# A change to a kernel

A Trainium2 kernel in raw Bass. Each change is traced through the code before it is run; then its result is given, and at the end why.

## The inputs

The reference program's inputs, by name, type and shape:

~~~text
L0_attn_x: float32 [8, 512, 128]
L0_attn_Wq: float32 [128, 128]
L0_attn_bq: float32 [128]
L0_attn_Wk: float32 [128, 128]
L0_attn_bk: float32 [128]
L0_attn_Wv: float32 [128, 128]
L0_attn_bv: float32 [128]
L0_attn_Wo: float32 [128, 128]
L0_attn_bo: float32 [128]
L0_attn_head_mask: float32 [16]
L0_ffn_Wfc_s: float32 [128, 512]
L0_ffn_bfc_s: float32 [512]
L0_ffn_Wproj_s: float32 [512, 128]
L0_ffn_bproj_s: float32 [128]
L0_ffn_Wr: float32 [128, 8]
L0_ffn_Wfc: float32 [8, 128, 512]
L0_ffn_bfc: float32 [8, 512]
L0_ffn_Wproj: float32 [8, 512, 128]
L0_ffn_bproj: float32 [8, 128]
~~~

## The kernel

This version passes the check below. Parts that the changes do not touch are left out, as marked.

~~~python
import struct
import concourse.bass as bass
from concourse import mybir
from contextlib import ExitStack
B, S, C = 8, 512, 128
H, D = 16, 8
J = 4
HG = H // J
P = 128
NT = S // P
PARTS = 3
PR = PARTS * D
# ... lines 13 to 15 left out
SH = 96
E, F = 8, 512
# ... lines 18 to 20 left out
TWO_MINUS_ONES = struct.unpack("f", struct.pack("I", 0xBF80BF80))[0]
# ... lines 22 to 25 left out
TH = TR // P
TILES = K2 * B * S // TR + E - 1
REGION = B * S + TR
ROW = C + 1
DEEP = 4
# ... lines 31 to 36 left out
def block_kernel(nc, x, WqT, WkT, WvT, WoT, bq, bk, bv, bo, head_mask, W1, b1, W2, b2, Wr, ident, iota8,
                 tri, region_at, row_ids, dump_ids, thresholds, tri8, tile_ids, tile_slots, region_row, out):
    f32, bf16, u32 = mybir.dt.float32, mybir.dt.bfloat16, mybir.dt.uint32
# ... lines 40 to 45 left out
    with ctx:
        def sb(name, shape, dt=f32):
            return ctx.enter_context(nc.sbuf_tensor(name, shape, dt))
        def sem(name):
            return ctx.enter_context(nc.semaphore(name))
        wq_sb, wk_sb, wv_sb = sb("wq_sb", [P, C]), sb("wk_sb", [P, C]), sb("wv_sb", [P, C])
        wo_sb = sb("wo_sb", [P, C])
        bq_sb, bk_sb = sb("bq_sb", [P, 1]), sb("bk_sb", [P, 1])
        bv_sb, bo_sb = sb("bv_sb", [P, C]), sb("bo_sb", [P, C])
        mask_sb = sb("mask_sb", [P, 1])
# ... lines 56 to 59 left out
        id_sb, id_bf = sb("id_sb", [P, P]), sb("id_bf", [P, P], bf16)
        iota_sb = sb("iota_sb", [P, E])
        neg_half, e_const = sb("neg_half", [P, B * NT]), sb("e_const", [P, B * NT])
        x_sb = sb("x_sb", [P, B * NT, C])
        stats = sb("stats", [P, B * NT, 6])
        mean, mean_d = sb("mean", [P, B * NT]), sb("mean_d", [P, B * NT])
        dev, mean_d2 = sb("dev", [P, B * NT]), sb("mean_d2", [P, B * NT])
        quarter, mean_d2q = sb("quarter", [P, NT]), sb("mean_d2q", [P, NT])
        neg_mean, neg_shift = sb("neg_mean", [P, NT]), sb("neg_shift", [P, NT])
# ... lines 69 to 74 stand in the diff
        v_all = sb("v_all", [P, B, NT, C])
        q_op = [sb(f"q_op{g}", [P, J, S], bf16) for g in range(HG)]
        k_op = [sb(f"k_op{g}", [P, J, S], bf16) for g in range(HG)]
        v_op = sb("v_op", [P, HG, NT, J, 32])
# ... lines 79 to 84 left out
        o_all = sb("o_all", [P, S // 32, HG, D])
# ... lines 86 to 89 left out
        top_i = sb("top_i", [P, NT, 8], u32)
# ... lines 91 to 93 left out
        dump_sb = sb("dump_sb", [P, K2 * E, TH, 1], u32)
        fill_sb = sb("fill_sb", [P, E, TH, ROW])
# ... lines 96 to 113 left out
        parts = probs.rearrange("p i j s -> p (i j s)").bitcast(bf16)[:, 0:DEEP * 2 * PARTS * S]
        parts = parts.rearrange("p (u w k s) -> p u w k s", u=DEEP, w=2, k=PARTS)
        at = [0]
        def place(rows, *shape):
# ... lines 118 to 138 left out
        ps = ctx.enter_context(nc.psum_tensor("ps", [P, 8, 512], f32))
        s_w1st, s_wom = sem("first_weights_loaded"), sem("wo_masked")
        s_apc = sem("projection_copied")
        s_wo, s_x, s_w, s_wffn = sem("wo_loaded"), [sem("x_loaded0"), sem("x_loaded1")], sem("weights_loaded"), sem("ffn_weights_loaded")
        s_const, s_idbf, s_pad = sem("constants_set"), sem("id_bf_set"), sem("padding_set")
        s_st, s_ve, s_rstd = sem("ln_steps"), sem("ln_var_eps"), sem("ln_rstd")
        s_xn, s_xnTp, s_xnT = sem("xn_ready"), sem("xnT_in_psum"), sem("xnT_ready")
        s_qp, s_kp, s_vp = sem("q_in_psum"), sem("k_in_psum"), sem("v_in_psum")
        s_qk32, s_hi, s_rest = sem("qk32_ready"), sem("first_parts_ready"), sem("rest_ready")
        s_mid, s_lo, s_v, s_scr = sem("second_parts_ready"), sem("third_parts_ready"), sem("v_stored"), [sem(f"scratch_stored{u}") for u in range(DEEP)]
# ... lines 149 to 153 left out
        s_vop, s_pv = sem("v_op_ready"), sem("pv_key_tiles_done")
# ... lines 155 to 158 left out
        s_fillrows, s_sl, s_yn, s_bn = sem("filling_rows_set"), sem("slot_sums"), sem("y_ready"), sem("ln2_begun")
# ... lines 160 to 163 left out
        s_put, s_fill, s_route = sem("slots_written"), sem("filling_written"), sem("routing_constants")
# ... lines 165 to 173 left out
        def wait(eng, s, n):
            if not (isinstance(n, int) and n <= 0):
                eng.wait_ge(s, n)
        def pairs(eng, body):
            with eng.Fori(0, B // 2 - 1) as it:
                body(it * 2, 0)
                body(it * 2 + 1, 1)
            body(B - 2, 0)
            body(B - 1, 1)
        def sequences(body):
            for b in range(B):
                body(b)
# ... lines 186 to 195 stand in the diff
        MX_STEP, YT_STEP = 7, 11
        AP_STEP = -10
        ROUTER_STEP, LOGITS_STEP = 0, 18
        ROUTER_PAIRS = (1, 2, 3, 4, 5)
        RANKS_AT, RANKS_STEP = 13, 31
        PUT_STEPS = (2, 5, 8, 11, 14, 17, 20, 23)
# ... lines 202 to 207 stand in the diff
            return J if isinstance(b, int) and b == B - 1 and hg >= HG - 2 else 2
        N_MAT = 4
        L2 = 9
        N_PAD = 5 + HG
        HALF_OUT = 16
# ... lines 213 to 215 left out
        ORDER = [("shared" if c == "s" else "routed", int(b)) for c, b in "r0 s4 r1 r4 s5 r5 r6 s6 r7 s7".split()]
        block = ctx.enter_context(nc.Block())
        @block.sync
        def _(sp):
            by_tile = x.rearrange("(n p) c -> p n c", p=P)
            first, others = TILE_PARTS
            sp.dma_start(x_sb[:, first, :], by_tile[:, first, :]).then_inc(s_x[0], 16)
            for dst, src in ((id_sb, ident), (wq_sb, WqT), (wk_sb, WkT)):
                sp.dma_start(dst[:, :], src).then_inc(s_w1st, 16)
            for dst, src in ((bq_sb, bq), (bk_sb, bk)):
                sp.dma_start(dst[:, :], src.rearrange("(c o) -> c o", o=1)).then_inc(s_w1st, 16)
            sp.dma_start(wv_sb[:, :], WvT).then_inc(s_w1st, 16)
            sp.dma_start(x_sb[:, others, :], by_tile[:, others, :]).then_inc(s_x[1], 16)
            for dst, src in ((bv_sb, bv), (bo_sb, bo)):
                sp.dma_start(dst[:, :], src.partition_broadcast(P)).then_inc(s_w, 16)
            sp.dma_start(iota_sb[:, :], iota8).then_inc(s_w, 16)
            sp.dma_start(mask_sb[:, :], head_mask.rearrange("(c o) -> c o", o=1)).then_inc(s_w, 16)
            sp.dma_start(wr_sb[:, :], Wr).then_inc(s_w, 16)
            for j in range(J):
                src = WoT.rearrange("(g j d) n -> j g d n", g=HG, j=J)[j]
                sp.dma_start(wo_sb[32 * j:32 * j + 32, :], src).then_inc(s_wo, 16)
            for dst, src in ((tri_f, tri), (reg_f, region_at), (thr_sb, thresholds), (tid_sb, tile_ids), (regr_sb, region_row), (tslot_sb, tile_slots)):
                sp.dma_start(dst[:, :], src).then_inc(s_route, 16)
            sp.dma_start(tri8_sb[:, :, :], tri8).then_inc(s_route, 16)
            sp.dma_start(ids_sb[:, :, :], row_ids.rearrange("(n p) k -> p n k", p=P)).then_inc(s_route, 16)
            sp.dma_start(dump_sb[:, :, :, :], dump_ids).then_inc(s_route, 16)
            def store_parts(b, u):
                sp.wait_ge(s_mid, 2 * b + 2)
# ... lines 244 to 246 left out
                sp.dma_start(to_q, parts[:, u, 0, :, :]).then_inc(s_scr[u], 16)
                sp.dma_start(to_k[:, 0:PARTS, :], parts[:, u, 1, :, :]).then_inc(s_scr[u], 16)
                sp.dma_start(to_k[:, PARTS:K_PARTS, :], parts[:, u, 1, 0:K_PARTS - PARTS, :]).then_inc(s_scr[u], 16)
            def load_group(b, hg):
                wait(sp, s_sb, (b * HG + hg - HG + 1) * (J * NT))
                for r in range(PARTS):
                    for scr, op, first in ((q_scr, q_op, 0), (k_scr, k_op, D * r)):
                        src = scr[b, :, :].rearrange("(x h) t -> x h t", h=H)[first:first + PR, J * hg:J * (hg + 1), :]
                        sp.dma_start(op[hg][PR * r:PR * (r + 1), :, :], src).then_inc(s_ld[hg], 16)
            def load_shift(b, hg):
                g = b * HG + hg
                sp.wait_ge(s_mxT, g + 1)
                for a in range(SHIFTS):
                    n = J * NT
                    sp.dma_start(q_op[hg][SH + a:SH + a + 1, :, :].rearrange("o j (n t) -> o (j n) t", t=P),
# ... lines 262 to 277 stand in the diff
                to = slots[E * REGION + TR * n:E * REGION + TR * (n + 1), :].rearrange("(h p) c -> p h c", p=P)
                sp.dma_start(to[:, :, 0:C], zero_sb[:, :, :]).then_inc(s_fill, 16)
                with nc.allow_non_contiguous_dma(reason="row numbers"):
                    sp.dma_start(to[:, :, C:ROW].bitcast(u32), dump_sb[:, E + n, :, :]).then_inc(s_fill, 16)
# ... lines 282 to 288 left out
            def feed(b):
                first, last = isinstance(b, int) and b == 0, isinstance(b, int) and b == B - 1
                for hg in range(HG):
                    if hg == 0:
                        load_group(b, HG - 1)
                    elif not last:
# ... lines 295 to 303 left out
            sp.wait_ge(s_fillrows, 1)
            pad_regs = [sp.alloc_register(f"pad{e}") for e in range(E)]
            sp.load(pad_regs, pad_row[0:1, :])
            for e in range(E):
                at = sp.snap(pad_regs[e], min_val=0, max_val=E * REGION - TR)
                sp.dma_start(slots[bass.ds(at, TR), :].rearrange("(h p) c -> p h c", p=P), fill_sb[:, e, :, :]).then_inc(s_fill, 16)
# ... lines 310 to 315 left out
            def load_tiles(it, n=RING):
                sp.load(row_regs, tab_row[0:1, bass.ds(it * RING, RING)])
                for u in range(n):
# ... lines 319 to 322 left out
                    sp.dma_start(y_tile[:, u, :, :], slots[bass.ds(at, TR), :].rearrange("(h p) c -> p h c", p=P)).then_inc(s_yl[u], 16)
# ... lines 324 to 334 left out
            for b in range(B):
# ... lines 336 to 341 left out
                sp.dma_start(out.rearrange("(n p) c -> p n c", p=P)[:, NT * b:NT * (b + 1), :],
                             x_sb[:, NT * b:NT * (b + 1), :]).then_inc(s_out, 16)
# ... lines 344 to 352 stand in the diff
                nc.gpsimd.tensor_tensor(rstd[:, some], var_eps[:, some], neg_half[:, some], ALU.pow).then_inc(s_rstd, 1)
            def third_parts(b):
                for w in range(2):
                    pool.wait_ge(s_mid, 2 * b + w + 1)
                    nc.gpsimd.tensor_tensor(parts[:, b % DEEP, w, 2, :], rest[:, b % 2, w, :], parts[:, b % DEEP, w, 1, :],
# ... lines 358 to 393 stand in the diff
                pool.wait_ge(s_st, (B // 2) * 7 + b + 1)
                wait(pool, s_yn, b)
                nc.gpsimd.tensor_tensor(mean_d[:, some], even[:, :, 1], odd[:, :, 1], ALU.subtract).then_inc(s_l2, 1)
                nc.gpsimd.tensor_tensor(mean[:, some], even[:, :, 1], odd[:, :, 1], ALU.add).then_inc(s_l2, 1)
                nc.gpsimd.tensor_tensor(dev[:, some], even[:, :, 2], odd[:, :, 2], ALU.add).then_inc(s_l2, 1)
                pool.wait_ge(s_l2, n + 3)
                nc.gpsimd.tensor_tensor(mean_d2[:, some], mean_d[:, some], mean_d[:, some], ALU.mult).then_inc(s_l2, 1)
                nc.gpsimd.tensor_scalar(neg_mean[:, :], mean[:, some], -0.5, None, ALU.mult).then_inc(s_l2, 1)
                nc.gpsimd.tensor_scalar(dev[:, some], dev[:, some], 1.0 / C, EPS, ALU.mult, ALU.add).then_inc(s_l2, 1)
                pool.wait_ge(s_l2, n + 6)
                nc.gpsimd.tensor_tensor(mean_d2q[:, :], mean_d2[:, some], quarter[:, :], ALU.mult).then_inc(s_l2, 1)
                pool.wait_ge(s_l2, n + 7)
                nc.gpsimd.tensor_tensor(var_eps[:, some], mean_d2q[:, :], dev[:, some], ALU.add).then_inc(s_l2, 1)
# ... lines 407 to 409 left out
                nc.gpsimd.tensor_tensor(neg_shift[:, :], neg_mean[:, :], rstd[:, some], ALU.mult).then_inc(s_scale, 1)
# ... lines 411 to 418 left out
            def max_split(g):
                m = mx[:, g % 2, :]
                pool.wait_ge(s_max, (g + 1) * (J * NT // 2))
                wait(pool, s_mxTp, g)
                nc.gpsimd.tensor_copy(mx_parts[:, 0:J * NT], m).then_inc(s_ms, 1)
                pool.wait_ge(s_ms, g + 1)
                nc.gpsimd.tensor_tensor(mx_parts[:, J * NT:2 * J * NT], m, mx_parts[:, 0:J * NT], ALU.subtract).then_inc(s_msp, 1)
            def y_row_ids(b):
                wait(pool, s_put, b * (16 * NC))
                nc.gpsimd.tensor_copy(y2[:, :, :, C].bitcast(u32), ids_sb[:, NT * b:NT * (b + 1), :]).then_inc(s_y, 1)
            def residual(b):
# ... lines 430 to 432 left out
                sl = x_sb[:, b * NT:(b + 1) * NT, :]
                nc.gpsimd.tensor_tensor(sl, sl, projected[:, :].rearrange("p (n c) -> p n c", c=C), ALU.add).then_inc(s_x2, 1)
            def count_rows(b):
                pool.wait_ge(s_ch, b + 1)
                nc.gpsimd.tensor_tensor(sum4[:, :, :], chosen[:, 0:NC // 2, :], chosen[:, NC // 2:NC, :], ALU.add).then_inc(s_sum, 1)
                nc.gpsimd.tensor_tensor(l_diff[:, b * NT:(b + 1) * NT], top8[:, :, 1], top8[:, :, 0], ALU.subtract).then_inc(s_gd, 1)
                pool.wait_ge(s_sum, 2 * b + 1)
                nc.gpsimd.tensor_tensor(sum2[:, :, :], sum4[:, 0:2, :], sum4[:, 2:4, :], ALU.add).then_inc(s_sum, 1)
                pool.wait_ge(s_sum, 2 * b + 2)
                pool.wait_ge(s_cn, (b + 1) * Q)
                nc.gpsimd.tensor_tensor(seq_n[:, :], sum2[:, 0, :], sum2[:, 1, :], ALU.add).then_inc(s_cn, 1)
            def find_slots(b):
                pool.wait_ge(s_cn, (b + 1) * Q + 1)
                pool.wait_ge(s_rk, b + 1)
                nc.gpsimd.tensor_tensor(run_bf[:, :], run_bf[:, :], seq_n[:, :], ALU.add).then_inc(s_cn, 1)
                pool.wait_ge(s_rkc, b + 1)
                nc.gpsimd.tensor_tensor(at_f[:, :, :], at_f[:, :, :], chosen[:, :, :], ALU.mult).then_inc(s_at, 1)
                pool.wait_ge(s_at, 4 * b + 1)
                nc.gpsimd.tensor_tensor(at4[:, :, :], at_f[:, :, 0:E // 2], at_f[:, :, E // 2:E], ALU.add).then_inc(s_at, 1)
                pool.wait_ge(s_at, 4 * b + 2)
                nc.gpsimd.tensor_tensor(at2[:, :, :], at4[:, :, 0:2], at4[:, :, 2:4], ALU.add).then_inc(s_at, 1)
                pool.wait_ge(s_at, 4 * b + 3)
                nc.gpsimd.tensor_tensor(slot_f[:, :], at2[:, :, 0], at2[:, :, 1], ALU.add).then_inc(s_at, 1)
                pool.wait_ge(s_at, 4 * b + 4)
                nc.gpsimd.tensor_copy(slot_u[:, :], slot_f[:, :]).then_inc(s_slot, 1)
            def put_rows(b, i, k):
                if i == 0 and k == 0:
                    pool.wait_ge(s_y, b + 1)
                    pool.wait_ge(s_slot, b + 1)
# ... lines 462 to 486 stand in the diff
                        max_split(g + 2)
                    if n == NC - 1 and b > 0:
# ... lines 489 to 492 left out
                max_split(g + 3)
# ... lines 494 to 497 left out
                if not last:
                    gather_v(b + 1, 0)
                    gather_v(b + 1, 1)
                    max_split(g + 4)
# ... lines 502 to 512 left out
            nc.gpsimd.tensor_tensor(l_exp[:, :], e_const[:, :], l_diff[:, :], ALU.pow).then_inc(s_ge, 1)
# ... lines 514 to 519 left out
            with pool.Fori(0, TILES // TQ) as it:
                for v in range(TQ):
                    put_results(it * TQ + v, v)
# ... lines 523 to 526 left out
            for n, b in enumerate(BY_POOL):
                some, r = slice(NT * b, NT * (b + 1)), r_seq[b]
                gates = top_p[:, :, some].rearrange("p k n -> p n k").unsqueeze(3).to_broadcast([P, NT, K2, C])
                pool.wait_ge(s_rl[b], 16)
                nc.gpsimd.tensor_tensor(r, r, gates, ALU.mult).then_inc(s_partp, 1)
                pool.wait_ge(s_partp, 2 * n + 1)
                nc.gpsimd.tensor_tensor(r[:, :, 0, :], r[:, :, 0, :], r[:, :, 1, :], ALU.add).then_inc(s_partp, 1)
                pool.wait_ge(s_partp, 2 * n + 2)
                nc.gpsimd.tensor_tensor(x_sb[:, some, :], x_sb[:, some, :], r[:, :, 0, :], ALU.add).then_inc(s_finp, 1)
# ... lines 536 to 569 stand in the diff
                    wait(act, s_put, b * (16 * NC))
                    wait(act, s_yTp, b)
                    act.sem_inc(s_nb, 1)
                last = nc.scalar.activation(y2[:, i, :, 0:C], x_sb[:, e_tile(b, i), :].unsqueeze(1).to_broadcast([P, K2, C]),
                                            ACT.Identity, bias=neg_shift[:, i:i + 1], scale=rstd[:, i:i + 1])
                if i == NT - 1:
                    last.then_inc(s_yn, 1)
            def copy_yT(b):
                act.wait_ge(s_yTp, b + 1)
                act.wait_ge(s_vop, (b + 1) * HG)
                nc.scalar.activation(yT[:, b, :], ps[:, BK_M, :], ACT.Copy).then_inc(s_yT, 1)
            def copy_logits(b):
                act.wait_ge(s_lgp, b + 1)
                wait(act, s_rt, b * R)
                nc.scalar.activation(logits[:, :, :], ps[:, BK_M, 0:NT * E].rearrange("p (n e) -> p n e", e=E), ACT.Copy).then_inc(s_lgc, 1)
            def copy_ranks(b):
                act.wait_ge(s_rk, b + 1)
                wait(act, s_slot, b)
                nc.scalar.activation(at_f[:, :, :], ps[:, BK_M, 0:NC * E].rearrange("p (c e) -> p c e", e=E), ACT.Copy).then_inc(s_rkc, 1)
            def copy_projection(b):
                act.wait_ge(s_ap, b + 1)
                wait(act, s_x2, b)
                nc.scalar.activation(projected[:, :], ps[:, BK_M, :], ACT.Copy).then_inc(s_apc, 1)
            def max_out(b, hg):
                g = b * HG + hg
                act.wait_ge(s_mxTp, g + 1)
                if hg >= 2:
                    act.wait_ge(s_sh[hg - 2], (b + 1) * (16 * SHIFTS))
                else:
# ... lines 599 to 604 stand in the diff
                    g = b * HG + hg
                    for i in range(NT):
                        wait(act, s_pv, (g - 1) * NT + i + 1)
                        for j in range(J):
                            n = g * (J * NT) + i * J + j
                            act.wait_ge(s_sb, n + 1)
                            nc.scalar.activation(probs[:, i, j, :], ps[:, BK_S + j % key_banks(b, hg), :],
                                                 ACT.Exp, scale=float(D) ** -0.5).then_inc(s_exp, 1)
                            if i * J + j == MX_STEP:
                                if hg < HG - 1:
                                    max_out(b, hg + 1)
                                elif not last_b:
# ... lines 617 to 629 left out
            def gelus(b):
                par = b % 2
                for c in range(FC):
# ... lines 633 to 635 left out
                    nc.scalar.activation(hid[:, par, c, :], ps[:, UP0 + c, :], ACT.Gelu_apprx_tanh,
                                         bias=b1_sb[:, E, c:c + 1]).then_inc(s_gelu, 1)
# ... lines 638 to 644 left out
            def tile_gelus(t, v):
                par = v % 2
                act.wait_ge(s_w1c, t + 1)
                for c in range(FC):
# ... lines 649 to 652 left out
                    nc.scalar.activation(hid_tile[:, par, c, :], ps[:, BK_TU + 2 * par + c // 2, TR * (c % 2):TR * (c % 2 + 1)],
                                         ACT.Gelu_apprx_tanh, bias=b1_cur[:, v, c:c + 1]).then_inc(s_th, 1)
            for u in range(RING):
                tile_gelus(u, u % TQ)
            with act.Fori(1, TILES // RING) as it:
                for u in range(RING):
                    tile_gelus(it * RING + u, u % TQ)
            for t in range(TILES // RING * RING, TILES):
                tile_gelus(t, t % TQ)
            act.wait_ge(s_tdn, TILES)
            for b in range(EARLY, B):
                gelus(b)
# ... lines 665 to 670 stand in the diff
                    dve.wait_ge(steps, at)
                    nc.vector.tensor_tensor(mean_d[:, some], even[:, :, 1], odd[:, :, 1], ALU.subtract).then_inc(steps, 1)
                    nc.vector.tensor_tensor(mean[:, some], even[:, :, 1], odd[:, :, 1], ALU.add).then_inc(steps, 1)
                    nc.vector.tensor_tensor(dev[:, some], even[:, :, 2], odd[:, :, 2], ALU.add).then_inc(steps, 1)
                elif part == 1:
                    dve.wait_ge(steps, at + 3)
                    nc.vector.tensor_tensor(mean_d2[:, some], mean_d[:, some], mean_d[:, some], ALU.mult).then_inc(steps, 1)
                    nc.vector.tensor_scalar(mean[:, some], mean[:, some], 0.5, None, ALU.mult).then_inc(steps, 1)
                    nc.vector.tensor_scalar(dev[:, some], dev[:, some], 1.0 / C, EPS, ALU.mult, ALU.add).then_inc(steps, 1)
                else:
                    dve.wait_ge(steps, at + 6)
                    nc.vector.scalar_tensor_tensor(out=var_eps[:, some], in0=mean_d2[:, some], scalar=0.25, in1=dev[:, some],
                                                   op0=ALU.mult, op1=ALU.add).then_inc(s_ve, 1)
            def ln1(n):
                some = slice(2 * NT * n, 2 * NT * (n + 1))
                if n < 2:
                    dve.wait_ge(s_x[n], 16)
                for t in range(some.start, some.stop):
                    last = nc.vector.bn_stats(stats[:, t, :], x_sb[:, t, :])
                last.then_inc(s_st, 1)
                for part in range(3):
                    moments(some, s_st, 7 * n + 1, part)
            def normalise(b, par):
                dve.wait_ge(s_rstd, b // 2 + 1)
                wait(dve, s_xnTp, b - 1)
                for i in range(NT):
                    t = e_tile(b, i)
# ... lines 698 to 734 stand in the diff
                if p == 0:
                    wait(dve, s_msp, g - 1)
                bank = BK_A + 2 * (p % 2)
                nc.vector.reduce_max(mx[:, slot % 2, 2 * p:2 * p + 2], ps[:, bank:bank + 2, :], AX.X).then_inc(s_max, 1)
            def out_norm(b, pair, step):
                n = b * (HG // 2) + pair
# ... lines 741 to 745 left out
                elif step == 1:
                    dve.wait_ge(s_ot, n + 1)
                    nc.vector.reciprocal(o_rec[:, :, :], both[:, :, :, 0]).then_inc(s_orec, 1)
                elif step == 2:
# ... lines 750 to 752 left out
                    nc.vector.tensor_tensor(o_all[:, :, 2 * pair:2 * pair + 2, :], both[:, :, :, 1:1 + D],
                                            o_rec[:, :, :].unsqueeze(3).to_broadcast([P, S // 32, 2, D]),
                                            ALU.mult).then_inc(s_onrm, 1)
# ... lines 756 to 759 left out
            def residual(b):
                dve.wait_ge(s_xbo, B)
                dve.wait_ge(s_ap, b + 1)
                sl = x_sb[:, b * NT:(b + 1) * NT, :]
                nc.vector.tensor_tensor(sl, ps[:, BK_M, :].rearrange("p (n c) -> p n c", c=C), sl, ALU.add).then_inc(s_x2, 1)
# ... lines 765 to 798 left out
            def slot_step(b, step):
                if step == 0:
                    dve.wait_ge(s_rk, b + 1)
                    nc.vector.tensor_tensor(at_f[:, :, :], ps[:, BK_M, 0:NC * E].rearrange("p (c e) -> p c e", e=E),
                                            chosen[:, :, :], ALU.mult).then_inc(s_sl, 1)
# ... lines 804 to 807 left out
            def count_step(b, step):
                if step == 0:
                    dve.wait_ge(s_ch, b + 1)
                    dve.wait_ge(s_cn, (b + 1) * Q)
                    nc.vector.reduce_sum(seq_n[:, :], chosen[:, :, :].rearrange("p c e -> p e c"), AX.X).then_inc(s_cn, 1)
                else:
# ... lines 814 to 823 stand in the diff
            nc.vector.memset(ones_bf[:, :], 1.0).then_inc(s_tab, 1)
            nc.vector.memset(tab_e[:, :], 0).then_inc(s_tab, 1)
            nc.vector.memset(run_bf[:, :], 0.0).then_inc(s_cn, Q)
            dve.wait_ge(s_tab, N_MAT)
            dve.wait_ge(s_cn, Q)
            def attend(b):
                first, last = isinstance(b, int) and b == 0, isinstance(b, int) and b == B - 1
                for hg in range(HG):
                    g = b * HG + hg
                    ahead = not last or hg < HG - 2
                    for p in range(PAIRS):
                        if ahead:
                            row_max(g + 2, p, hg)
                        if 3 <= p < 7 and hg == 2:
                            out_norm(b, 0, p - 3)
                        elif 3 <= p < 7 and hg == 0 and not first:
# ... lines 840 to 854 left out
            nc.vector.tensor_tensor(l_diff[:, (B - 1) * NT:B * NT], top8[:, :, 1], top8[:, :, 0], ALU.subtract).then_inc(s_gd, 1)
            def add_shared(b):
                dve.wait_ge(s_dn, b + 1)
                sl = x_sb[:, NT * b:NT * (b + 1), :]
                nc.vector.tensor_tensor(sl, ps[:, DN0 + b % 2, :].rearrange("p (n c) -> p n c", c=C), sl, ALU.add).then_inc(s_mix, 1)
# ... lines 860 to 946 left out
            nc.vector.tensor_scalar(l_sum[:, :], l_exp[:, :], 1.0, None, ALU.add).then_inc(s_gate, 1)
# ... lines 948 to 950 left out
            nc.vector.tensor_tensor(top_p[:, 1, :], l_exp[:, :], top_p[:, 0, :], ALU.mult).then_inc(s_gate, 1)
            dve.wait_ge(s_gate, 3)
            def combine(b, n):
# ... lines 954 to 956 left out
                for k in range(K2):
                    if k:
                        dve.wait_ge(s_part, n + 1)
                    for t in range(NT * b, NT * (b + 1)):
                        last = nc.vector.scalar_tensor_tensor(
                            out=x_sb[:, t, :], in0=r_seq[b][:, t % NT, k, :], scalar=top_p[:, k, t:t + 1],
                            in1=x_sb[:, t, :], op0=ALU.mult, op1=ALU.add)
# ... lines 964 to 969 left out
                        dve.wait_ge(s_fin, BY_DVE.index(b) + 1)
                    add_shared(b)
# ... lines 972 to 1004 stand in the diff
                    pe.wait_ge(s_ld[hg], (b + 1) * (16 * N_LD))
                if a % 2 == 0:
                    wait(pe, s_max, (b * HG + hg) * (J * NT // 2) + a // 2 - 1)
                for c in QUARTERS:
                    last = nc.tensor.matmul(ps[c, BK_A + a % 4, :], q_op[hg][0:SH, j, P * i + c.start:P * i + c.stop],
                                            k_op[hg][0:SH, j, :], start=True, stop=True)
                if a % 2:
                    last.then_inc(s_sa, 1)
            def key_scores(b, hg, i, j):
# ... lines 1014 to 1018 left out
                elif i > 0 or hg == HG - 1:
# ... lines 1020 to 1029 left out
            def pv(b, hg, i, half):
                g = b * HG + hg
                cols = slice(S // 2 * half, S // 2 * (half + 1))
                if half == 0:
                    pe.wait_ge(s_exp, g * (J * NT) + (i + 1) * J)
                    if i == 0:
                        if hg % 2 == 0:
                            wait(pe, s_ot, g // 2)
                        pe.wait_ge(s_vop, g + 1)
# ... lines 1039 to 1044 left out
            def max_rows(b, hg):
                g = b * HG + hg
                pe.wait_ge(s_msp, g + 1)
                wait(pe, s_mxT, g)
                if hg == 2:
                    wait(pe, s_apc, b)
                if hg == 0 and not (isinstance(b, int) and b < 2):
                    pe.wait_ge(s_lgc, b - 1)
                if hg == 1 and not (isinstance(b, int) and b < 2):
                    pe.wait_ge(s_rkc, b - 1)
                nc.tensor.matmul(ps[0:SHIFTS * J * NT, BK_M, 0:P], mx_parts[:, 0:SHIFTS * J * NT], id_bf[:, :],
                                 start=True, stop=True).then_inc(s_mxTp, 1)
            def project_out(b, i):
                if i == 0:
                    pe.wait_ge(s_wom, 1)
# ... lines 1060 to 1085 left out
            def ranks(b):
                pe.wait_ge(s_ch, b + 1)
                pe.wait_ge(s_cn, (b + 1) * Q)
                last_mx = NG if isinstance(b, int) and b >= B - 2 else (b + 2) * HG + 1
# ... lines 1090 to 1094 left out
                    nc.tensor.matmul(ps[:, BK_M, E * d:n], ones_bf[:, :],
                                     chosen[:, 0:NC - d, :].rearrange("p c e -> p (c e)"), start=False, stop=False)
                every = ps[:, BK_M, 0:n].rearrange("p (c e) -> p c e", e=E)
# ... lines 1098 to 1112 stand in the diff
                for hg in range(HG):
                    for s in range(J * NT):
                        key_scores(b, hg, s // J, s % J)
                        for a in ROW_TILES[s % J]:
                            if hg < HG - 2:
                                row_scores(b, hg + 2, s // J * J + a)
                            elif not last_b:
                                row_scores(b + 1, hg - 2, s // J * J + a)
                        if s == MX_STEP:
                            if hg < HG - 1:
                                max_rows(b, hg + 1)
                            elif not last_b:
                                max_rows(b + 1, 0)
# ... lines 1126 to 1183 left out
            def tile_T(it, u):
                t = it * RING + u
                par = u % 2
# ... lines 1187 to 1191 left out
            def tile_up(t, v):
                par = v % 2
# ... lines 1194 to 1202 left out
            def tile_down(t, v):
                par = v % 2
# ... lines 1205 to 1276 left out
~~~

## The check

Each version is built for the chip and then run in the instruction-level simulator with its race detector on. The run must end, and the outputs must be finite and agree with the reference within bounds. A version can fail by a data race, a semaphore race, a deadlock, NaN or inf, wrong values, a read of memory that it has not written, or a refusal by the build. The simulator fills memory that was never written with NaN and refuses most reads of bytes that still belong to an earlier tile.

## Change 1, to the kernel above

~~~diff
--- before.py
+++ after.py
@@ -69,6 +69,7 @@
         var_eps, rstd = sb("var_eps", [P, B * NT]), sb("rstd", [P, B * NT])
         xn = sb("xn", [P, 2, NT, C])
         xnT = sb("xnT", [P, 2, S])
+        warm = sb("warm", [P, 1])
         qk32 = sb("qk32", [P, 2, 2, S])
         rest = sb("rest", [P, 2, 2, S])
         route_sb = sb("route_sb", [P, NT * K2 * ROW + E * B * S // TR + E * E + K2 * TABLE * E])
@@ -186,10 +187,11 @@
         N_W1ST, N_W = 6, 5
         TILE_PARTS = (slice(0, 2 * NT), slice(2 * NT, B * NT))
         N_WFFN = 2 * NE + 2
-        N_SCR = 3
+        N_SCR, N_CONST = 3, 3 * HG
         N_ROUTE = 9
         N_LD = 6
-        XNT_ACT = (1, 2, 3)
+        ROWS_FROM, ROWS_EACH, MX_AT = 3, ((2,), (1, 1, 1), (1, 1, 1), (1, 1, 1), (1, 1, 1)), 10
+        BK_X = 0
         UP0, DN0 = 0, 4
         BK_TT, BK_TU, BK_TD = 0, 2, 6
         BK_S, BK_A, BK_O, BK_M = 0, 2, 6, 7
@@ -202,6 +204,15 @@
         ROW_TILES = ((0, 1), (), (2, 3), ())
         PV_SLOTS = ((11, 12, 13, 15, 17, 19, 21, 23), (9, 11, 13, 15, 17, 19, 21, 23))
         R, Q = 4, 2
+        def q_bank(b):
+            return 2 + b % 2 if b < ROWS_FROM else 1
+        def k_bank(b):
+            return 4 + b % 2 if b < ROWS_FROM else 6
+        def first_rows(b, place):
+            if b < ROWS_FROM or place >= len(ROWS_EACH[b - ROWS_FROM]):
+                return range(0)
+            n = sum(sum(each) for each in ROWS_EACH[:b - ROWS_FROM]) + sum(ROWS_EACH[b - ROWS_FROM][:place])
+            return range(n, n + ROWS_EACH[b - ROWS_FROM][place])
         def e_tile(b, i):
             return b * NT + i
         def key_banks(b, hg):
@@ -262,16 +273,16 @@
                                  mxT[n * a:n * (a + 1), hg % 2, :]).then_inc(s_sh[hg], 16)
             for b in range(B):
                 store_parts(b, b % DEEP)
-                if b == DEEP - 1:
-                    sp.wait_ge(s_const, 3 * HG)
+                if b == 0:
+                    sp.wait_ge(s_const, N_CONST)
                     sp.wait_ge(s_scr[0], 16 * N_SCR)
                     load_group(0, 0)
-                elif b == DEEP + 1:
-                    load_group(0, 1)
-            load_group(0, 2)
+                elif b < 3:
+                    load_group(0, b)
+                elif b == B - 2:
+                    load_shift(0, 0)
             for u in range(DEEP):
                 sp.wait_ge(s_scr[u], (B // DEEP) * (16 * N_SCR))
-            load_shift(0, 0)
             sp.wait_ge(s_route, 16 * N_ROUTE)
             sp.wait_ge(s_pad, N_PAD)
             for n in range(E):
@@ -344,9 +355,6 @@
             sp.wait_ge(s_out, 16 * B)
         @block.gpsimd
         def _(pool):
-            def zero_scores(hg):
-                for op in (q_op, k_op):
-                    nc.gpsimd.memset(op[hg][:, :, :].bitcast(f32), 0.0).then_inc(s_const, 1)
             def ln1_rstd(n):
                 some = slice(2 * NT * n, 2 * NT * (n + 1))
                 pool.wait_ge(s_ve, n + 1)
@@ -358,36 +366,27 @@
                                             ALU.subtract).then_inc(s_lo, 1)
             nc.gpsimd.memset(neg_half[:, :], -0.5).then_inc(s_pad, 1)
             for hg in range(HG - 1):
-                zero_scores(hg)
+                nc.gpsimd.memset(q_op[hg][:, :, :].bitcast(f32), 0.0).then_inc(s_const, 1)
+                nc.gpsimd.memset(k_op[hg][0:SH, :, :].bitcast(f32), 0.0).then_inc(s_const, 1)
             pool.wait_ge(s_pad, 1)
-            pool.wait_ge(s_const, 2 * (HG - 1))
             ln1_rstd(0)
-            zero_scores(HG - 1)
+            pool.wait_ge(s_xn, 2)
             nc.gpsimd.memset(v_op[:, :, :, :, :], 0.0).then_inc(s_pad, 1)
             ln1_rstd(1)
-            pool.wait_ge(s_const, 2 * HG)
-            pool.wait_ge(s_pad, 2)
-            pool.wait_ge(s_rstd, 2)
-            for hg in range(HG):
-                nc.gpsimd.memset(k_op[hg][SH:P, :, :].bitcast(f32), TWO_MINUS_ONES).then_inc(s_const, 1)
-            pool.wait_ge(s_const, 3 * HG)
+            third_parts(0)
             ln1_rstd(2)
-            third_parts(0)
             third_parts(1)
             ln1_rstd(3)
+            pool.wait_ge(s_pad, 2)
             for hg in range(HG):
                 nc.gpsimd.memset(v_op[:, hg, :, :, HALF_OUT * (hg % 2):HALF_OUT * (hg % 2) + 1], 1.0).then_inc(s_pad, 1)
-            nc.gpsimd.memset(fill_sb[:, :, :, 0:C], 0.0).then_inc(s_pad, 1)
-            nc.gpsimd.memset(e_const[:, :], 2.718281828459045).then_inc(s_pad, 1)
-            nc.gpsimd.memset(quarter[:, :], 0.25).then_inc(s_pad, 1)
-            pool.wait_ge(s_pad, N_PAD)
-            for b in range(2, B):
+            for b in range(2, B - 2):
                 third_parts(b)
-            pool.wait_ge(s_v, B)
             def gather_v(b, hg):
                 wait(pool, s_pv, NT * (b * HG + hg - HG + 1))
                 src = v_all[:, b, :, J * D * hg:J * D * (hg + 1)].rearrange("p n (j d) -> p n j d", j=J)
-                nc.gpsimd.tensor_copy(v_op[:, hg, :, :, HALF_OUT * (hg % 2) + 1:HALF_OUT * (hg % 2) + 1 + D], src).then_inc(s_vop, 1)
+                bias = bv_sb[:, J * D * hg:J * D * (hg + 1)].rearrange("p (j d) -> p j d", j=J).unsqueeze(1).to_broadcast([P, NT, J, D])
+                nc.gpsimd.tensor_tensor(v_op[:, hg, :, :, HALF_OUT * (hg % 2) + 1:HALF_OUT * (hg % 2) + 1 + D], src, bias, ALU.add).then_inc(s_vop, 1)
             def ln2_scales(b):
                 some, n = slice(0, NT), b * L2
                 even, odd = stats[:, some, 0:3], stats[:, some, 3:6]
@@ -462,25 +461,39 @@
                     pool.sem_inc(s_go, 1)
                 nc.gpsimd.indirect_dma_start(slots, bass.IndirectOffsetOnAxis(slot_u[:, K2 * i + k:K2 * i + k + 1], 0),
                                              y2[:, i, k, :], None).then_inc(s_put, 16)
+            max_split(0)
+            for b in range(B - 2, B):
+                third_parts(b)
+            pool.wait_ge(s_v, B)
+            pool.wait_ge(s_w, 16 * N_W)
+            pool.wait_ge(s_pad, 2 + HG)
             gather_v(0, 0)
             gather_v(0, 1)
-            max_split(0)
-            pool.wait_ge(s_wo, 16 * J)
-            pool.wait_ge(s_w, 16 * N_W)
-            nc.gpsimd.tensor_scalar(wo_sb[:, :], wo_sb[:, :], mask_sb[:, 0:1], None, ALU.mult).then_inc(s_wom, 1)
-            pool.wait_ge(s_xn, B)
-            with pool.Fori(0, B) as b:
-                sl = x_sb[:, bass.ds(b * NT, NT), :]
+            def add_bias(b):
+                if b == 0:
+                    pool.wait_ge(s_xn, B)
+                sl = x_sb[:, b * NT:(b + 1) * NT, :]
                 nc.gpsimd.tensor_tensor(sl, sl, bo_sb[:, :].unsqueeze(1).to_broadcast([P, NT, C]), ALU.add).then_inc(s_xbo, 1)
-            pool.wait_ge(s_route, 16 * N_ROUTE)
-            nc.gpsimd.tensor_copy(fill_sb[:, :, :, C:ROW].bitcast(u32), dump_sb[:, 0:E, :, :]).then_inc(s_fillrows, 1)
+            def prepare_tables():
+                nc.gpsimd.memset(fill_sb[:, :, :, 0:C], 0.0).then_inc(s_pad, 1)
+                nc.gpsimd.memset(e_const[:, :], 2.718281828459045).then_inc(s_pad, 1)
+                nc.gpsimd.memset(quarter[:, :], 0.25).then_inc(s_pad, 1)
+                pool.wait_ge(s_pad, N_PAD)
+                pool.wait_ge(s_wo, 16 * J)
+                nc.gpsimd.tensor_scalar(wo_sb[:, :], wo_sb[:, :], mask_sb[:, 0:1], None, ALU.mult).then_inc(s_wom, 1)
+                pool.wait_ge(s_route, 16 * N_ROUTE)
+                nc.gpsimd.tensor_copy(fill_sb[:, :, :, C:ROW].bitcast(u32), dump_sb[:, 0:E, :, :]).then_inc(s_fillrows, 1)
             def route_step(b, n):
                 pool.wait_ge(s_exp, b * HG * J * NT + PUT_STEPS[n] + 1)
                 put_rows(b - 2, n // K2, n % K2)
             def gather_and_route(b):
                 g, last = b * HG, b == B - 1
                 max_split(g + 1)
+                if b == 0:
+                    prepare_tables()
                 for n in range(NC):
+                    if b == 0:
+                        add_bias(n)
                     if n == NC // 2:
                         gather_v(b, 2)
                     if PUT_STEPS[n] > J * NT > PUT_STEPS[n - 1]:
@@ -536,34 +549,31 @@
         @block.scalar
         def _(act):
             act.wait_ge(s_w1st, 16 * N_W1ST)
-            def copy_xnT(b, par):
+            nc.scalar.activation(warm[:, :], bq_sb[:, :], ACT.Exp)
+            def copy_xnT(b):
                 act.wait_ge(s_xnTp, b + 1)
                 wait(act, s_vp, b - 1)
-                nc.scalar.activation(xnT[:, par, :], ps[:, par, :], ACT.Copy).then_inc(s_xnT, 1)
-            def first_parts(b, par, u, it):
-                for w, (ready, bias) in enumerate(((s_qp, bq_sb), (s_kp, bk_sb))):
-                    act.wait_ge(ready, b + 1)
-                    wait(act, s_rest, 2 * (b - 2) + w + 1)
-                    nc.scalar.activation(qk32[:, par, w, :], ps[:, 2 + 2 * w + par, :], ACT.Identity,
-                                         bias=bias[:, 0:1]).then_inc(s_qk32, 1)
-                    act.wait_ge(s_qk32, 2 * b + w + 1)
-                    wait(act, s_scr[u], it * (16 * N_SCR))
-                    nc.scalar.activation(parts[:, u, w, 0, :], qk32[:, par, w, :], ACT.Copy).then_inc(s_hi, 1)
-            def second_parts(b, par, u):
-                for w in range(2):
-                    act.wait_ge(s_rest, 2 * b + w + 1)
-                    nc.scalar.activation(parts[:, u, w, 1, :], rest[:, par, w, :], ACT.Copy).then_inc(s_mid, 1)
-            def split(b, par, u, it):
-                first_parts(b, par, u, it)
-                if b + 1 in XNT_ACT:
-                    copy_xnT(b + 1, 1 - par)
-                if not (isinstance(b, int) and b == 0):
-                    second_parts(b - 1, 1 - par, (u - 1) % DEEP)
-            for u in range(DEEP):
-                split(u, u % 2, u, 0)
-            for u in range(DEEP):
-                split(B - DEEP + u, u % 2, u, 1)
-            second_parts(B - 1, 1, DEEP - 1)
+                nc.scalar.activation(xnT[:, b % 2, :], ps[:, BK_X, :], ACT.Copy).then_inc(s_xnT, 1)
+            def first_part(b, w):
+                ready, bias, bank = ((s_qp, bq_sb, q_bank(b)), (s_kp, bk_sb, k_bank(b)))[w]
+                act.wait_ge(ready, b + 1)
+                wait(act, s_scr[b % DEEP], b // DEEP * (16 * N_SCR))
+                nc.scalar.activation(parts[:, b % DEEP, w, 0, :], ps[:, bank, :], ACT.Identity, bias=bias[:, 0:1]).then_inc(s_hi, 1)
+            def second_part(b, w):
+                act.wait_ge(s_rest, 2 * b + w + 1)
+                nc.scalar.activation(parts[:, b % DEEP, w, 1, :], rest[:, b % 2, w, :], ACT.Copy).then_inc(s_mid, 1)
+            def store_v(b):
+                act.wait_ge(s_vp, b + 1)
+                nc.scalar.activation(v_all[:, b, :, :], ps[:, BK_X, :].rearrange("p (n c) -> p n c", c=C), ACT.Copy).then_inc(s_v, 1)
+            copy_xnT(0)
+            for b in range(B):
+                first_part(b, 0)
+                if b + 1 < B:
+                    copy_xnT(b + 1)
+                first_part(b, 1)
+                store_v(b)
+                second_part(b, 0)
+                second_part(b, 1)
             def ln2_normalise(b, i):
                 if i == 0:
                     act.wait_ge(s_scale, b + 1)
@@ -599,6 +609,8 @@
                     wait(act, s_sh[hg + 2], b * (16 * SHIFTS))
                 nc.scalar.activation(mxT[:, hg % 2, :], ps[0:SHIFTS * J * NT, BK_M, 0:P], ACT.Copy).then_inc(s_mxT, 1)
             max_out(0, 0)
+            for u in range(DEEP):
+                act.wait_ge(s_scr[u], (B // DEEP) * (16 * N_SCR))
             def exps(b):
                 first, last_b = isinstance(b, int) and b == 0, isinstance(b, int) and b == B - 1
                 for hg in range(HG):
@@ -665,6 +677,10 @@
         @block.vector
         def _(dve):
             nc.vector.memset(mx_parts[:, :], 0.0).then_inc(s_idbf, 1)
+            for hg in range(HG):
+                nc.vector.memset(k_op[hg][SH:P, :, :].bitcast(f32), TWO_MINUS_ONES).then_inc(s_const, 1)
+            nc.vector.memset(q_op[HG - 1][:, :, :].bitcast(f32), 0.0).then_inc(s_const, 1)
+            nc.vector.memset(k_op[HG - 1][0:SH, :, :].bitcast(f32), 0.0).then_inc(s_const, 1)
             def moments(some, steps, at, part):
                 even, odd = stats[:, some, 0:3], stats[:, some, 3:6]
                 if part == 0:
@@ -698,37 +714,12 @@
                     last = nc.vector.tensor_scalar(xn[:, par, i, :], x_sb[:, t, :], mean[:, t:t + 1], rstd[:, t:t + 1],
                                                    ALU.subtract, ALU.mult)
                 last.then_inc(s_xn, 1)
-            def copy_xnT(b, par):
-                dve.wait_ge(s_xnTp, b + 1)
-                wait(dve, s_vp, b - 1)
-                nc.vector.tensor_copy(xnT[:, par, :], ps[:, par, :]).then_inc(s_xnT, 1)
-            def store_v(b, par):
-                dve.wait_ge(s_vp, b + 1)
-                nc.vector.tensor_tensor(v_all[:, b, :, :], ps[:, 6 + par, :].rearrange("p (n c) -> p n c", c=C),
-                                        bv_sb[:, :].unsqueeze(1).to_broadcast([P, NT, C]), ALU.add).then_inc(s_v, 1)
             def take_rest(b, w):
+                bias, bank = ((bq_sb, q_bank(b)), (bk_sb, k_bank(b)))[w]
                 dve.wait_ge(s_hi, 2 * b + w + 1)
                 wait(dve, s_lo, 2 * (b - 2) + w + 1)
-                nc.vector.tensor_tensor(rest[:, b % 2, w, :], qk32[:, b % 2, w, :], parts[:, b % DEEP, w, 0, :],
-                                        ALU.subtract).then_inc(s_rest, 1)
-            ln1(0)
-            normalise(0, 0)
-            normalise(1, 1)
-            copy_xnT(0, 0)
-            ln1(1)
-            for b in range(B):
-                if b + 1 < B and b + 1 not in XNT_ACT:
-                    copy_xnT(b + 1, 1 - b % 2)
-                if b in (0, 2):
-                    ln1(2 + b // 2)
-                if b + 2 < B:
-                    normalise(b + 2, b % 2)
-                take_rest(b, 0)
-                take_rest(b, 1)
-                if b == 0:
-                    dve.wait_ge(s_w, 16 * N_W)
-                    nc.vector.tensor_copy(id_bf[:, :], id_sb[:, :]).then_inc(s_idbf, 1)
-                store_v(b, b % 2)
+                nc.vector.scalar_tensor_tensor(out=rest[:, b % 2, w, :], in0=ps[:, bank, :], scalar=bias[:, 0:1],
+                                               in1=parts[:, b % DEEP, w, 0, :], op0=ALU.add, op1=ALU.subtract).then_inc(s_rest, 1)
             PAIRS = J * NT // 2
             def row_max(g, p, slot):
                 dve.wait_ge(s_sa, g * PAIRS + p + 1)
@@ -814,10 +805,30 @@
                     dve.wait_ge(s_cn, (b + 1) * Q + 1)
                     dve.wait_ge(s_sl, 1)
                     nc.vector.tensor_tensor(run_bf[:, :], run_bf[:, :], seq_n[:, :], ALU.add).then_inc(s_cn, 1)
-            for p in range(PAIRS):
-                row_max(0, p, 0)
-            for p in range(PAIRS):
-                row_max(1, p, 1)
+            def first_max(b, place):
+                for n in first_rows(b, place):
+                    row_max(n // PAIRS, n % PAIRS, n // PAIRS)
+            dve.wait_ge(s_w1st, 16 * N_W1ST)
+            ln1(0)
+            normalise(0, 0)
+            normalise(1, 1)
+            ln1(1)
+            for b in range(B):
+                if b in (0, 1):
+                    ln1(2 + b)
+                if b == 2:
+                    dve.wait_ge(s_w, 16 * N_W)
+                    nc.vector.tensor_copy(id_bf[:, :], id_sb[:, :]).then_inc(s_idbf, 1)
+                if len(first_rows(b, 1)):
+                    first_max(b, 0)
+                take_rest(b, 0)
+                first_max(b, 1)
+                take_rest(b, 1)
+                if b + 2 < B:
+                    normalise(b + 2, b % 2)
+                first_max(b, 2 if len(first_rows(b, 1)) else 0)
+            for n in range(sum(sum(each) for each in ROWS_EACH), 2 * PAIRS):
+                row_max(n // PAIRS, n % PAIRS, n // PAIRS)
             dve.wait_ge(s_route, 16 * N_ROUTE)
             nc.vector.tensor_copy(tri_bf[:, :], tri_f[:, :]).then_inc(s_tab, 1)
             nc.vector.tensor_copy(reg_bf[:, :], reg_f[:, :]).then_inc(s_tab, 1)
@@ -972,33 +983,26 @@
         @block.tensor
         def _(pe):
             pe.wait_ge(s_w1st, 16 * N_W1ST)
-            def transpose_x(b, par):
+            def transpose_x(b):
                 pe.wait_ge(s_xn, b + 1)
-                wait(pe, s_xnT, b - 1)
-                for i in range(NT):
-                    last = nc.tensor.transpose(ps[:, par, P * i:P * (i + 1)], xn[:, par, i, :], id_sb[:, :])
-                last.then_inc(s_xnTp, 1)
-            def project(b, par):
-                pe.wait_ge(s_xnT, b + 1)
-                wait(pe, s_qk32, 2 * (b - 1))
-                nc.tensor.matmul(ps[:, 2 + par, :], wq_sb[:, :], xnT[:, par, :], start=True, stop=True).then_inc(s_qp, 1)
-                nc.tensor.matmul(ps[:, 4 + par, :], wk_sb[:, :], xnT[:, par, :], start=True, stop=True).then_inc(s_kp, 1)
-                if not (isinstance(b, int) and b == B - 1):
-                    transpose_x(b + 1, 1 - par)
                 wait(pe, s_v, b - 1)
                 for i in range(NT):
-                    last = nc.tensor.matmul(ps[:, 6 + par, C * i:C * (i + 1)], xnT[:, par, P * i:P * (i + 1)], wv_sb[:, :],
+                    last = nc.tensor.transpose(ps[:, BK_X, P * i:P * (i + 1)], xn[:, b % 2, i, :], id_sb[:, :])
+                last.then_inc(s_xnTp, 1)
+            def project(b, w):
+                bank, weights, done = ((q_bank(b), wq_sb, s_qp), (k_bank(b), wk_sb, s_kp))[w]
+                if w == 0:
+                    pe.wait_ge(s_xnT, b + 1)
+                if b == 2 or b > ROWS_FROM:
+                    pe.wait_ge(s_rest, 2 * (b - 1 if b > ROWS_FROM else 0) + w + 1)
+                nc.tensor.matmul(ps[:, bank, :], weights[:, :], xnT[:, b % 2, :], start=True, stop=True).then_inc(done, 1)
+            def project_v(b):
+                if b + 1 < B:
+                    pe.wait_ge(s_xnT, b + 2)
+                for i in range(NT):
+                    last = nc.tensor.matmul(ps[:, BK_X, C * i:C * (i + 1)], xnT[:, b % 2, P * i:P * (i + 1)], wv_sb[:, :],
                                             start=True, stop=True)
                 last.then_inc(s_vp, 1)
-            transpose_x(0, 0)
-            project(0, 0)
-            project(1, 1)
-            with pe.Fori(1, B // 2 - 1) as it:
-                project(it * 2, 0)
-                project(it * 2 + 1, 1)
-            project(B - 2, 0)
-            project(B - 1, 1)
-            pe.wait_ge(s_qk32, 2 * B)
             def row_scores(b, hg, a):
                 j, i = a // NT, a % NT
                 if a == 0:
@@ -1098,15 +1102,32 @@
                 nc.tensor.matmul(every, ones_bf[:, :], run_bf[:, :].unsqueeze(1).to_broadcast([P, NC, E]), start=False, stop=False)
                 nc.tensor.matmul(every, ones_bf[:, :], reg_bf[:, :].unsqueeze(1).to_broadcast([P, NC, E]),
                                  start=False, stop=True).then_inc(s_rk, 1)
-            for hg in range(2):
-                for a in range(J * NT):
-                    row_scores(0, hg, a)
-                    if hg == 1 and a == 7:
-                        pe.wait_ge(s_xnT, B)
-                        pe.wait_ge(s_v, B)
-                        pe.wait_ge(s_w, 16 * N_W)
-                        pe.wait_ge(s_idbf, 2)
-                        max_rows(0, 0)
+            def first_scores(pair):
+                if pair == 0:
+                    pe.wait_ge(s_rest, 2 * ROWS_FROM)
+                for a in (2 * pair, 2 * pair + 1):
+                    row_scores(0, a // (J * NT), a % (J * NT))
+                if pair == MX_AT:
+                    pe.wait_ge(s_idbf, 2)
+                    max_rows(0, 0)
+            transpose_x(0)
+            for b in range(B):
+                project(b, 0)
+                if b + 1 < B:
+                    transpose_x(b + 1)
+                if len(first_rows(b, 1)):
+                    for n in first_rows(b, 0):
+                        first_scores(n)
+                project(b, 1)
+                for n in first_rows(b, 1):
+                    first_scores(n)
+                project_v(b)
+                for n in first_rows(b, 2 if len(first_rows(b, 1)) else 0):
+                    first_scores(n)
+            for n in range(sum(sum(each) for each in ROWS_EACH), J * NT):
+                first_scores(n)
+            pe.wait_ge(s_v, B)
+            pe.wait_ge(s_rest, 2 * B)
             pe.wait_ge(s_tab, N_MAT)
             def attend(b):
                 first, last_b = isinstance(b, int) and b == 0, isinstance(b, int) and b == B - 1
~~~

### Trace

1. The hunks in order.
- `warm` [P, 1] is added in SBUF.
- Constants: `N_CONST`, `ROWS_FROM`, `ROWS_EACH`, `MX_AT`, `BK_X = 0`.
- Helpers `q_bank`, `k_bank`, `first_rows`: banks 2 to 5 for b < 3, then banks 1 and 6.
- Sync: `load_group(0, 0..2)` at b = 0, 1, 2 and `load_shift(0, 0)` at b = 6; s_const, s_scr, s_mxT.
- Pool start: memsets partly moved away, `third_parts` reordered; s_const, s_pad, s_xn, s_lo.
- `gather_v` adds `bv_sb`.
- Pool: `max_split(0)` before `third_parts(6)` and `third_parts(7)`; `add_bias` and `prepare_tables` move into `gather_and_route(0)`.
- ACT: warm-up Exp; new `copy_xnT`, `first_part`, `second_part`, `store_v`; banks 0 to 6; s_xnT, s_hi, s_mid, s_v.
- ACT: waits on s_scr before `exps`.
- DVE: memsets on k_op and q_op; `take_rest` reads PSUM; new prologue mixing in `row_max`.
- PE: one bank 0 for transposes and V; new waits; row scores mixed into the projections.

2. Do the s_const and s_pad counts match? HG is 4. Pool gives 2·3 = 6 and DVE gives 4 + 2 = 6, so 12 = `N_CONST`, and sync waits for the whole total. Row ranges 0:96 and 96:128 of k_op are disjoint. s_pad: 1 (neg_half) + 1 (v_op) + 4 + 3 = 9 = `5 + HG`. Both close.

3. Can the early `max_split(0)` deadlock? `ROWS_EACH` gives pairs 0-1 at b = 3, 2-4 at b = 4, 5-7 at b = 5, 8-10 at b = 6, 11-13 at b = 7, and 14-15 after. `max_split(0)` wants s_max 8, met by DVE in b = 5. `take_rest(7)` wants s_lo up to 12, which `third_parts(5)` supplies before `max_split(0)`. `max_rows(0, 0)` at pair 10 wants s_msp 1, behind s_mid 12 only, and ACT reaches that in b = 5. No cycle.

4. Does sync's `load_shift(0, 0)` at b = 6 block `store_parts(7)` for ever? It wants s_mxT 1 from `max_out(0, 0)`, after ACT's trip 7. That trip wants `s_scr[3]` at 48, given by `store_parts(3)`, already issued. The ACT waits for 96 follow `max_out`, so store 7 can still come. Closed. `load_group(0, 1)` and `(0, 2)` read sequence 0's scratch, covered by the earlier wait on `s_scr[0]`.

5. Is sync starved by the later s_pad? It waits for 9 before `feed`. `prepare_tables` comes after `max_split(1)`, which wants s_max 16 and s_mxTp 1; neither needs `feed`. The weights and route loads were issued earlier. Closed.

6. Are the Q and K banks reused safely? b = 2 goes to banks 2 and 4 and waits s_rest 1 and 2, so `take_rest(0, w)` has read them; DVE had waited s_hi, so ACT had read them too. b = 3 uses banks 1 and 6 for the first time. b = 4 waits s_rest 7 and 8; b = 7 waits 13 and 14. Row scores use banks 2 to 5 after `pe.wait_ge(s_rest, 2 * ROWS_FROM)`, that is 6, so sequences 0 to 2 are drained. ACT and DVE do not read one bank together, because `take_rest` waits s_hi. The DVE instruction has one PSUM tensor input, which the PSUM page of the Trainium skill permits. Closed.

7. SBUF reuse. `xnT[b % 2]` is rewritten after `wait(act, s_vp, b - 1)`, so V of b − 2 is done. `rest[b % 2]` waits s_lo of b − 2, and that Pool step had waited s_mid. `parts` slot u waits `s_scr[u]` 48 from b = 4. `bv_sb` is read by `gather_v` after s_w. `warm` is written and never read; its input is covered by s_w1st. `rest` = bank + bias − first part, the same value as before. LN: `normalise(4)` wants s_rstd 3, after `third_parts(0)`, which needs only trip 0. Closed.

8. Bank 0 now holds both the transposed x and V. Are its writes ordered with ACT's reads? PE writes it in `transpose_x(b+1)` after `wait(pe, s_v, b - 1)` evaluated at b+1, and in `project_v(b)` after `pe.wait_ge(s_xnT, b + 2)`.
- b = 0: transpose 0, transpose 1 (s_v 0, so no wait). Transpose 0 was copied because `project(0, 0)` waited s_xnT 1. V 0 then waits s_xnT 2.
- b = 3: transpose 4 waits s_v 3, so V 2 was stored; V 3 waits s_xnT 5. Good.
- b = 6: transpose 7 waits s_v 6, so V 5 was stored; V 6 waits s_xnT 8 and writes bank 0, s_vp = 7.
- b = 7: `if b + 1 < B` is false twice. There is no `transpose_x(8)`, so no wait for s_v 7, and `project_v(7)` waits for nothing. It overwrites bank 0, which `store_v(6)` on ACT must still read.

9. Does another wait order `store_v(6)` before `project_v(7)`? ACT's trip 6 is `first_part(6, 0)`, `copy_xnT(7)`, `first_part(6, 1)`, `store_v(6)`, `second_part(6, ·)`. PE must learn of something ACT did after `store_v(6)`: s_v 7, s_mid 13, or a consequence.
PE's waits after V 6 are:
- pair 10: s_max 9; then s_idbf 2 and s_msp 1. Pool's history at `max_split(0)` ends at s_mid 12, i.e. `second_part(5, 1)`.
- `project(7, 0)`: s_xnT 8 and s_rest 13.
- pair 11 (hg 1, a = 6): s_max 8 + 3 − 1 = 10.
- `project(7, 1)`: s_rest 14, that is `take_rest(6, 1)`, which waited s_hi 14, `first_part(6, 1)`, just before `store_v(6)`; its s_lo wait is 10, sequence 4.
- pair 12 (a = 8): s_max 11, `row_max` of pair 10, which follows `take_rest(6, 1)` on DVE and waits only s_sa.
None reaches `store_v(6)`. The final `pe.wait_ge(s_v, B)` comes after V 7.

10. Consequence: ACT's read of bank 0 in `store_v(6)` and PE's four writes in `project_v(7)` touch all 128 partitions and the same columns, and nothing orders them. Timing usually leaves ACT room, since two projections and four row-score sets lie between, but no semaphore says so. The PSUM page states that a TensorE write and a ScalarE read of one bank and quadrant at once collide, and that hardware does not arbitrate.

11. Remaining places: `add_bias` waits s_xn 8 before changing x_sb, and `residual` on DVE waits s_xbo 8. `probs`, over `parts`, is written after the 96 counts on each `s_scr[u]`. Bank 7 is used by `max_rows` only in the prologue. PE's waits for s_v 8 and s_rest 16 free banks 0, 1 and 6 before `attend`. These close.

12. The one fault found is the last V projection overwriting bank 0 without a wait for s_v 7. It is unordered on every schedule, since the missing edge is structural, so the race detector should report it; values would likely still be right and no deadlock is met earlier. The forecast is a data race on PSUM bank 0.

Verdict before the run: it fails with a data race (chance of passing: 8 in 100).

### Result

The version failed with a data race.

~~~text
PsumBankConflict: PSUM bank conflict (core 0): PE WRITE(ps) and the earlier Activation READ(ps) both use PSUM bank 0, partitions 0-31, and nothing orders them: the earlier instruction is Activation instruction #42 and engine PE is only synchronized with Activation instructions through #41.
Prior Instruction I-1882 : ACT Activation wait:S[v_in_psum]>=7 out=[dt.float32@v_all_set+3072:[[4096, 128], [1, 512]]] in=[dt.float32@ps_set:[[4096, 128], [1, 512]], 0, 1, 0] func=ActivationFunctionType.Copy  update:S[v_stored]++1
Current Instruction I-6018 :  PE Matmult out=[dt.float32@ps_set:[[4096, 128], [1, 128]]] in=[dt.float32@wv_sb_set:[[128, 128], [1, 128]], dt.float32@xnT_set+512:[[1024, 128], [1, 128]]] start_tensor_calc=True stop_tensor_calc=True tile_size=(128, 128) tile_position=(0, 0) 
~~~

## Trying a fix

Steps 8 to 10 found this fault. I-6018 is the first matmul of `project_v(7)`; I-1882, waiting on v_in_psum 7, is `store_v(6)`, Activation instruction #42. PE is synchronized only through #41, which is `first_part(6, 1)`. The last trip needs its own wait for s_v 7.

~~~diff
--- before.py
+++ after.py
@@ -1000,4 +1000,6 @@
                 if b + 1 < B:
                     pe.wait_ge(s_xnT, b + 2)
+                else:
+                    pe.wait_ge(s_v, b)
                 for i in range(NT):
                     last = nc.tensor.matmul(ps[:, BK_X, C * i:C * (i + 1)], xnT[:, b % 2, P * i:P * (i + 1)], wv_sb[:, :],
~~~

At b = 7 the wait asks s_v for 7, which only `store_v(0)` to `store_v(6)` can supply, so bank 0 has been read before V 7 overwrites it. Earlier trips keep s_xnT, whose copy follows the previous V store on ACT. No cycle appears: `store_v(6)` needs s_vp 7, already given by V 6. The remaining risk is a second fault behind this one, in the reordered prologue or in `attend`, including lines left out. Chance of passing: 85 in 100.

The patched version passed the check.

The run confirms that the wait for s_v 7 removes the conflict on bank 0, and that no second fault shows in the simulator; the patched version was not run on a chip. The patch cures the fault. It gives up only the overlap of `store_v(6)` with the matmuls of `project_v(7)`, which share the bank and may not overlap. The earlier trips need no such branch, and the merged bank stays.

## Why change 1 failed

What decides is that PE's write and ACT's read in one PSUM bank and one 32-partition quadrant need an order between them, and the message says that nothing orders them. The PSUM page of the Trainium skill adds that the hardware does not arbitrate such a collision and that the reader mostly gets wrong data, so a chip is exposed if the two overlap. It is exposed as well if PE writes first, because `store_v(6)` would then store values of sequence 7.

Before the change V had banks 6 and 7 by parity, apart from the transposes, and every `project` from b = 2 on waited for s_v b − 1 before its V matmuls, the last trip included.

The trace in hindsight. The forecast of the trace was right. Step 8 found the missing wait at b = 7, and step 9 decided it by showing that PE's knowledge of ACT stops at `first_part(6, 1)`.

Step 10 is false in one count: "two projections and four row-score sets lie between". Between `project_v(6)` and `project_v(7)` stand pairs 10, 11 and 12, that is six `row_scores`, besides `max_rows` and two projections. The verdict does not rest on it.

The pass of the patched version bears out steps 3, 4 and 5 in the simulator: the reordered prologue does not deadlock.

To carry over. When two uses are merged into one PSUM bank and each is guarded by the other's wait, run the last trip, where one use drops out, and check that the remaining write is still ordered after the last reader, by its own wait or through another one.
